# A change to a kernel

A Trainium2 kernel in raw Bass. Each change is traced through the code before it is run; then its result is given, and at the end why.

## The inputs

The reference program's inputs, by name, type and shape:

~~~text
L0_attn_x: float32 [1, 4096, 256]
L0_attn_w_in_local: float32 [768, 256]
L0_attn_b_in_local: float32 [768]
L0_attn_w_out_local: float32 [256, 256]
L0_attn_b_out_local: float32 [256]
L0_attn_w_in_global: float32 [768, 256]
L0_attn_b_in_global: float32 [768]
L0_attn_w_out_global: float32 [256, 256]
L0_attn_b_out_global: float32 [256]
L0_ffn_gate_weight: float32 [32, 256]
L0_ffn_e_score_correction_bias: float32 [32]
L0_ffn_experts_gate_up: float32 [32, 256, 256]
L0_ffn_experts_down: float32 [32, 256, 128]
L0_ffn_shared_gate_w: float32 [256, 256]
L0_ffn_shared_up_w: float32 [256, 256]
L0_ffn_shared_down_w: float32 [256, 256]
~~~

## The kernel

This version passes the check below. Parts that the changes do not touch are left out, as marked.

~~~python
from contextlib import ExitStack
import numpy as np
import concourse.bass as bass
from concourse import mybir
F32 = mybir.dt.float32
I32 = mybir.dt.int32
U32 = mybir.dt.uint32
ALU = mybir.AluOpType
ACT = mybir.ActivationFunctionType
X_AXIS = mybir.AxisListType.X
P = 128
D = 256
KC = D // P
T = 4096
NT = T // P
E = 32
I = 128
# ... lines 18 to 24 left out
SEG = 64
NSEG = T // SEG
HL, HDL = 8, 32
HG, HDG = 4, 64
# ... lines 29 to 31 left out
CAP = P + T
# ... lines 33 to 60 left out
class Steps:
    def __init__(self, eng, sem):
        self.eng, self.sem, self.base, self.n = eng, sem, 0, 0
    def rebase(self, base):
        self.base, self.n = base, 0
    def did(self, ins):
        ins.then_inc(self.sem, 1)
        self.n += 1
    def sync(self):
        self.eng.wait_ge(self.sem, self.base + self.n)
    def then(self, ins):
        self.did(ins)
        self.sync()
def build(nc, x_in, gate_t, gate_bias, wgu_in, wdn_in, wsg_in, wsu_in, wsd_in,
          wi_l, bi_l, wo_l, bo_l, wi_g, bi_g, wo_g, bo_g, out):
    ctx = ExitStack()
    with ctx:
        def sb(name, shape, dt=F32):
            return ctx.enter_context(nc.sbuf_tensor(name, shape, dt))
        def sem(name):
            return ctx.enter_context(nc.semaphore(name))
# ... lines 82 to 90 left out
        wol = sb("wol", [P, KC, D])
        wig = sb("wig", [P, KC, 3 * D])
        wog = sb("wog", [P, KC, D])
        bil = sb("bil", [P, 3 * KC])
        big = sb("big", [P, 3 * KC])
        bout = sb("bout", [P, 2, D])
        gbias = sb("gbias", [P, E])
        ident = sb("ident", [P, P])
        ones = sb("ones", [P, P])
        before = sb("before", [P, P])
        share_of = sb("share_of", [P, 2])
        share_rstd = sb("share_rstd", [P, NT, 2])
        minus_mean = sb("minus_mean", [P, NT, 2])
# ... lines 104 to 153 left out
        red = sb("red", [P, D])
        two_sums = [yb[:, 2 * j:2 * j + 2, :] for j in range(2)]
        third_sum = [red[:], sg[:].rearrange("p j i -> p (j i)")]
# ... lines 157 to 166 left out
        def share(*shape):
            n = int(np.prod(shape))
            v = flat[:, at[0]:at[0] + n]
            at[0] += n
# ... lines 171 to 178 stand in the diff
        ot = share(D)
        xn2t = [xbt[:], share(2, D)]
        def rows_t(n):
            return xn2t[n // 2 % 2][:, n % 2, :]
# ... lines 183 to 185 left out
        seg_v = flat[:, own_at + P:own_at + 3 * P]
        seg_ot = flat[:, own_at + 3 * P:own_at + 4 * P]
        seg_qk = yb[:, 0, :].rearrange("p (m s) -> p m s", m=4)
        seg_sub = yb[:, 1:3, :].rearrange("p a (h s) -> p (a h) s", h=HG)
        seg_pt = yb[:, 3, :].rearrange("p (h s) -> p h s", h=HG)
        seg_max = sb("seg_max", [NSEG, HG])
        seg_den = sb("seg_den", [NSEG, HG])
        seg_rden = sb("seg_rden", [NSEG, HG])
# ... lines 194 to 196 left out
        psum_ = sb("psum_", [P, HL])
        prob = sb("prob", [P, HL, SEG])
# ... lines 199 to 204 stand in the diff
        ps = ctx.enter_context(nc.psum_tensor("ps", [P, 8, 512], F32))
        ld_x = [sem(f"ld_x{k}") for k in range(3)]
# ... lines 207 to 259 left out
        class CombineSems:
            def __init__(self, n):
# ... lines 262 to 268 left out
                self.red = s("cb_red")
                self.part = s("cb_part")
                self.sum = s("cb_sum")
                self.out = s("cb_out")
        class SumSems:
            def __init__(self):
                s = lambda name: sem(f"{name}_0")
                self.ans = [[s(f"cs_ans{part}_{j}") for j in range(3)] for part in range(2)]
                self.four = s("cs_four")
                self.pair = s("cs_pair")
                self.own = s("cs_own")
                self.sum = s("cs_sum")
        R = [RouteSems(n) for n in range(2)]
        X = [ExpertSems(n) for n in range(2)]
        C0, C1 = SumSems(), CombineSems(1)
        m_w = sem("mean_weights")
        row_b = sem("row_biases")
        row_v = sem("row_vector")
        row_p = sem("row_tensor")
# ... lines 288 to 293 stand in the diff
        a_xts = sem("at_xts")
        a_qk = sem("at_qk")
        a_qks = sem("at_qks")
# ... lines 297 to 300 left out
        a_ex = sem("at_ex")
        a_pr = sem("at_prob")
        a_pt = sem("at_pt")
# ... lines 304 to 307 left out
        a_out = sem("at_out")
        a_x2 = sem("at_x2")
# ... lines 310 to 346 left out
        def sp_route(sp, s, more=None):
# ... lines 348 to 360 left out
        def sp_experts(sp, r, s):
# ... lines 362 to 366 left out
            def body(g, peeled):
                for q in range(4):
                    n = g * 4 + q
                    first = sp.value_load(itab[0:1, bass.ds(n + 2 * P, 1)], min_val=0, max_val=E * CAP - P)
                    if not peeled:
                        sp.wait_ge(s.tx, n - 3)
                        sp.wait_ge(s.pick, n * 2 - 6)
                    sp.dma_start(blk[:, q, :], rows_dram[bass.ds(first, P), :]).then_inc(s.ld[q], 16)
# ... lines 375 to 497 left out
        def pool_sum(pool, s):
            for i in range(NT):
                two = sums_of[i % 3][1]
                pool.wait_ge(s.ans[1][i % 3], 16 * (i // 3 + 1))
                pool.tensor_tensor(two[:, 0:D], two[:, 0:D], two[:, D:], ALU.add).then_inc(s.pair, 1)
        def pool_combine(pool, s):
            def body(i, j):
                for k, sums in enumerate((two_sums[j][:, 0, :], two_sums[j][:, 1, :], third_sum[j])):
                    pool.wait_ge(s.red, i * 2 + (1 if k < 2 else 2))
                    if k:
                        pool.wait_ge(s.part, i * 3 + k)
                    pool.sem_inc(ppassed, 1)
                    pool.tensor_tensor(xtile(i), xtile(i), sums, ALU.add).then_inc(s.part, 1)
            by_pairs(pool, NT, body)
        QK, HD, VO, RT = 4, 5, 6, 7
        T2, OUT = 0, HD
        V0 = D
        RK_ATTEND = 1
        AFTER_S = P
        LG0, RK0 = 2 * P, 2 * P + 2 * E
        def mm(out_, lhs, rhs, start=True, stop=True):
            return nc.tensor.matmul(out_, lhs, rhs, start=start, stop=stop)
# ... lines 520 to 533 left out
        def pe_route_rk(pe, s, p, bank):
# ... lines 535 to 538 left out
            mm(rk(2, 1), ones[:], sel[:, 1, :], start=False).then_inc(s.rk, 1)
# ... lines 540 to 566 left out
            def body(p, k):
                transposed(p + 1, 1 - k)
                positive(pe, s.rkr, p)
                pe_route_rk(pe, s, p, VO)
                for t in range(2):
                    pe_shared_dn(pe, s, p * 2 + t, t)
                gate_up(p + 1)
# ... lines 574 to 585 left out
        def pe_experts(pe, s):
# ... lines 587 to 594 left out
            def tx(n, q):
                pe.wait_ge(s.ld[q], 16 * (n // 4 + 1) if isinstance(n, int) else n * 4 + (16 - 4 * q))
# ... lines 597 to 599 left out
            def step(n, q, m=None):
# ... lines 601 to 613 left out
                if m is None or n >= 2:
# ... lines 615 to 617 left out
                    mm(ps[:, DN + j, 0:D], hbt[:, j, :], wdn[:, bass.ds(e2 * D, D)]).then_inc(s.d, 1)
                if m is None or 1 <= n < NB + 1:
                    pe.wait_ge(s.h, n)
                    pe.transpose(ps[:, HT + 1 - j, 0:P], hb[:, 1 - j, :], ident[:]).then_inc(s.ht, 1)
# ... lines 622 to 635 left out
        def pe_combine(pe, s):
            def gate_up(i, q):
                pe.wait_ge(s.xs[q], 16 * (i // 4 + 1) if isinstance(i, int) else i * 4 + (16 - 4 * q))
# ... lines 639 to 660 left out
        def pe_sum(pe, s):
            def body(i, q):
                j = i % 3
                four = sums_of[j][0]
                pe.wait_ge(s.ans[0][j], 16 * (i // 3 + 1))
                positive(pe, s.sum, i - 3)
                for k in range(4):
                    m = mm(ps[:, q, 0:D], ident[:], four[:, k * D:(k + 1) * D], start=(k == 0), stop=(k == 3))
                m.then_inc(s.four, 1)
            def mean(i):
                pe.wait_ge(m_w, i // 4 + 1)
                for c in range(KC):
                    m = mm(ps[:, MEANS, c * NSEG + 2 * i:c * NSEG + 2 * i + 2], xres[:, i, c * P:(c + 1) * P],
                           share_rstd[:, i, :])
                return m
            for i in range(NT):
# ... lines 677 to 748 stand in the diff
            for m_ in range(2):
                q = 2 * half + m_
                for c in range(KC):
                    m = mm(ps[:, bank, m_ * 2 * P:(m_ + 1) * 2 * P].rearrange("p (t q) -> p t q", t=2),
                           wil[:, c, q * P:(q + 1) * P], xn2t[k][:, :, c * P:(c + 1) * P],
                           start=(c == 0), stop=(c == KC - 1))
            m.then_inc(a_qk, 1)
        def pe_v(pe, i, n):
            positive(pe, a_vs, i)
            for g in range(2):
                for c in range(KC):
                    for half in range(2):
                        m = mm(ps[half * SEG:(half + 1) * SEG, VO, V0 + g * P:V0 + (g + 1) * P],
                               rows_t(n)[:, c * P + g * SEG:c * P + (g + 1) * SEG],
# ... lines 763 to 786 stand in the diff
            pe.sem_inc(a_passed, 1)
            for g in range(2):
                for r in range(4):
                    for half, bank in enumerate((HD, VO)):
                        keys, at_ = slice(half * SEG, (half + 1) * SEG), g * P + r * HDL
                        m = mm(ps[HDL * r:HDL * (r + 1), bank, g * SEG:(g + 1) * SEG],
                               vv[keys, j, at_:at_ + HDL], pt[keys, g * 4 + r, :])
            m.then_inc(a_o, 1)
        def pe_attend(pe, i, j, k, between):
            def turn(place):
# ... lines 797 to 803 stand in the diff
                        a, b = HDL * r, SEG * g
                        keys = slice(j * P + b, j * P + b + SEG)
                        m = mm(ps[b:b + SEG, r, c * SEG:(c + 1) * SEG], qt[k][a:a + HDL, c, keys],
                               kt[a:a + HDL, c, keys])
            m.then_inc(a_s, 1)
            turn("after scores")
            if exists(i - 1):
                pe_mix(pe, i - 1, 1 - j)
            if exists(i + 2 - j):
                pe_qk(pe, i + 4 - j, j, i, 1 - k)
            turn("after qk")
            if exists(i - 1):
                pe_out(pe, i - 1)
            turn("after out")
            if exists(i + 1):
                pe_v(pe, i + 1, 2 * k + j + 1)
            turn("after v")
            if exists(i + 4):
                pe_t2(pe, i + 4)
            turn("before prob")
            pe.wait_ge(a_pr, i + 1)
            if exists(i + 2 - j):
                pe.wait_ge(a_qks, i + 3)
            pe.sem_inc(a_passed, 1)
            for r in range(4):
                for g in range(2):
                    seg = slice(g * SEG, (g + 1) * SEG)
                    m = pe.transpose(ps[:, QK + g, r * SEG:(r + 1) * SEG],
# ... lines 832 to 838 stand in the diff
                        pe.wait_ge(s.ex, p - 1)
                    pe_route_t(pe, s, p * 2 - 2, 2 * (1 - k))
                def ranks():
                    if pair_exists(p - 2):
                        pe.wait_ge(a_ex, min(p * 2 + 2, NT) if isinstance(p, int) else p * 2 + 2)
                        pe_route_rk(pe, s, p - 2, RK_ATTEND)
                def second():
                    pe_route_lg(pe, s, p * 2 - 2, 2 * (1 - k))
                    pe_route_t(pe, s, p * 2 - 1, 2 * (1 - k) + 1)
                def before_prob():
                    ranks()
                    if pair_exists(p - 1):
                        second()
                odd = {}
                odd["before prob"] = before_prob
                if pair_exists(p - 1):
                    odd["after v"] = first
                    odd["last"] = lambda: pe_route_lg(pe, s, p * 2 - 1, 2 * (1 - k) + 1)
# ... lines 857 to 863 stand in the diff
                        pe_mix(pe, NT - 1, 1)
                        pe_out(pe, NT - 1)
                    ranks()
                    if pair_exists(p - 1):
# ... lines 868 to 878 stand in the diff
            act.wait_ge(s.xt, i + 1)
            if s is R[0]:
# ... lines 881 to 883 left out
            act.copy(xnt[:, j, :], ps[:, RT, 0:D]).then_inc(s.xts, 1)
# ... lines 885 to 889 left out
        def act_route_rows(act, s, p, k):
# ... lines 891 to 893 left out
            act.copy(rows[:, 2 * k:2 * k + 2, 0:D], xn[:, 2 * k:2 * k + 2, :]).then_inc(s.rx, 1)
# ... lines 895 to 905 left out
            def body(p, k):
                shared(p)
                transposed(p + 1, 1 - k)
                act_route_rows(act, s, p, k)
            transposed(0, 0)
            pairs_by_two(act, body, NT // 2)
        def act_experts(act, s):
            def xt_copy(n, j):
                act.wait_ge(s.tx, n + 1)
                positive(act, s.gu, n - 1)
                act.copy(xbt[:, j, :], ps[:, TX + j, 0:D]).then_inc(s.xt, 1)
            def step(n, j, m=None):
# ... lines 918 to 921 left out
                if m is None or n >= 1:
                    act.wait_ge(s.ht, n)
                    positive(act, s.d, n - 2)
                    act.copy(hbt[:, 1 - j, :], ps[:, HT + 1 - j, 0:P]).then_inc(s.hts, 1)
# ... lines 926 to 939 left out
            def body(i, j):
                act.wait_ge(s.gu, i + 1)
                positive(act, s.h, i - 1)
                act.activation(ssg[:, j, :], ps[:, j, 0:SI], ACT.Silu).then_inc(s.sg, 1)
            by_pairs(act, NT, body)
# ... lines 945 to 955 stand in the diff
            act.wait_ge(a_v, i + 1)
            positive(act, a_o, i - 1)
            act.copy(vv[:, j, :], ps[:, VO, V0:V0 + D]).then_inc(a_vs, 1)
        def act_qk(act, p, half, k, bank=QK):
            act.wait_ge(a_qk, p * 2 + 1 + half)
            positive(act, a_s, p * 2 - 2 + 2 * half)
            dst = kt if half else qt[k]
            for m_ in range(2):
                b = 2 * half + m_
                a = act.activation(dst[:, m_, :], ps[:, bank, m_ * 2 * P:(m_ + 1) * 2 * P], ACT.Identity,
                                   bias=bil[:, b:b + 1])
            a.then_inc(a_qks, 1)
        def act_heads(act, i):
            act.wait_ge(a_o, i + 1)
            positive(act, a_out, i)
            act.copy(ot.rearrange("p (c q) -> p c q", c=KC), ps[:, HD:VO + 1, 0:P]).then_inc(a_ots, 1)
# ... lines 972 to 981 stand in the diff
            act.copy(pt.rearrange("p (g r) q -> p g (r q)", g=2), ps[:, QK:QK + 2, 0:4 * SEG]).then_inc(a_pts, 1)
        def act_attend(act, i, p, j, k, between):
            def turn(place):
                if place in between:
                    between[place]()
            if exists(i - 1):
                act_prob(act, i - 1)
            turn("first")
# ... lines 990 to 992 left out
            for h in range(HL):
                r, c = h % 4, h // 4
                at_ = 2 * r + c
                a = act.activation(ssub[:, at_, :], ps[:, r, c * SEG:(c + 1) * SEG], ACT.Exp,
                                   bias=nmax[:, h:h + 1], scale=float(HDL) ** -0.5,
                                   accum_out=psum_[:, at_:at_ + 1])
            a.then_inc(a_ex, 1)
            turn("after exp")
# ... lines 1001 to 1004 left out
            turn("after v")
            if exists(i + 4):
                act_xt(act, i + 4, 2 * k + j)
            turn("last")
# ... lines 1009 to 1016 stand in the diff
                    odd["after v"] = lambda: act_route_xt(act, s, p * 2 - 2, 2 * (1 - k))
                def last():
                    if pair_exists(p - 1):
                        act_route_xt(act, s, p * 2 - 1, 2 * (1 - k) + 1)
                    if pair_exists(p - 2):
                        act_route_rows(act, s, p - 2, k)
                odd["last"] = last
                if pair_exists(p):
                    act_attend(act, p * 2, p, 0, k, even)
                    act_attend(act, p * 2 + 1, p, 1, k, odd)
                else:
                    act_route_ex(act, s, p - 2)
                    if p == NT // 2:
                        act_prob(act, NT - 1)
                        act_heads(act, NT - 1)
# ... lines 1032 to 1045 stand in the diff
            st.then(v.tensor_scalar(a, var, EPS, None, ALU.add))
            st.then(v.tensor_scalar(b.bitcast(I32), a.bitcast(I32), 1, None, ALU.arith_shift_right))
            st.then(v.tensor_scalar(y.bitcast(I32), b.bitcast(I32), -1.0, float(MAGIC), ALU.mult, ALU.add))
# ... lines 1049 to 1051 left out
        def newton(st, y, a, b, steps):
            v = nc.vector
            for _ in range(steps):
                st.then(v.tensor_tensor(b, y, y, ALU.mult))
                st.then(v.scalar_tensor_tensor(out=b, in0=b, scalar=-0.5, in1=a, op0=ALU.mult, op1=ALU.mult))
                st.then(v.scalar_tensor_tensor(out=y, in0=b, scalar=1.5, in1=y, op0=ALU.add, op1=ALU.mult))
        def xtile(i):
            return xres[:, bass.ds(i, 1), :].rearrange("p a d -> p (a d)")
        def mean_of(i):
            return mv[:, bass.ds(i, 1), 0:1].rearrange("p a b -> p (a b)")
        def v_statistics(v, st, i, n, steps=3):
            st.sync()
            v.sem_inc(vpassed, 1)
            for t in range(n):
                st.did(v.bn_stats(stats4[:, t, :], xtile(i + t)))
# ... lines 1067 to 1114 left out
        def v_route_ranks(v, st, s, p, bank):
# ... lines 1116 to 1118 left out
            v.tensor_tensor(base[:], ps[:, bank, RK0 + 2 * E:RK0 + 3 * E], base[:], ALU.add).then_inc(s.rkr, 1)
# ... lines 1120 to 1145 left out
        def v_pairs(v, st, body, last, steps, rest=2):
# ... lines 1147 to 1159 left out
        def v_route(v, st, s):
            st.then(v.tensor_copy(base[:], iota_cap[:]))
            def statistics(p):
                if pair_exists(p):
                    v_statistics(v, st, p * 2, 4)
# ... lines 1165 to 1170 left out
            def add_shared(p):
                for t in range(2):
                    v.wait_ge(s.sh_d, p * 2 + t + 1)
                    v.scalar_tensor_tensor(out=xtile(p * 2 + t), in0=ps[:, SHARED_DN + t, 0:D], scalar=HALF,
                                           in1=xtile(p * 2 + t), op0=ALU.mult, op1=ALU.add).then_inc(s.sh_x, 1)
            def body(p, k):
                if pair_exists(p + 1):
                    v_norm(v, s, p + 1, 1 - k, 2 - 2 * k)
                v_route_groups(v, st, s, p)
                v_route_six(v, st, s, p)
                hidden(p)
                v_route_ranks(v, st, s, p, VO)
                v_route_weights(v, st, s, p, k)
                v_route_slots(v, st, s, p, k)
                add_shared(p)
                if isinstance(p, int) and p < 2:
                    v.wait_ge(ld_x[p + 1], 16)
                if k == 0:
                    statistics(p + 2)
# ... lines 1190 to 1231 left out
        def v_experts(v, st, s):
            start = st.base + st.n
            st.rebase(start)
            def pick(n, q):
                v.wait_ge(s.ld[q], 16 * (n // 4 + 1) if isinstance(n, int) else n * 4 + (16 - 4 * q))
# ... lines 1237 to 1274 left out
        def v_sum(v, st, s):
            def own(i):
                v.wait_ge(s.pair, i + 1)
                v.tensor_tensor(xtile(i), sums_of[i % 3][1][:, 0:D], xtile(i), ALU.add).then_inc(s.own, 1)
            def stats_of(i):
                v.wait_ge(s.sum, i + 1)
# ... lines 1281 to 1287 left out
            def roots(g, turn):
                a, b = newt[:, 0, 0:4], newt[:, 1, 0:4]
                if turn == 0:
                    st.sync()
                    st.did(v.tensor_copy(mv[:, bass.ds(g * 4, 4), :], mv4[:]))
                    seed(st, mv4[:, :, 1], rstd4[:], a, b)
                else:
                    newton(st, rstd4[:], a, b, 1)
                    if turn == 3:
                        four = slice(g * 4, g * 4 + 4)
                        st.did(v.tensor_copy(rstd[:, four], rstd4[:]))
                        st.then(v.tensor_tensor(share_rstd[:, four, :],
                                                share_of[:].unsqueeze(1).to_broadcast([P, 4, 2]),
                                                rstd4[:].unsqueeze(2).to_broadcast([P, 4, 2]), ALU.mult))
                        v.scalar_tensor_tensor(out=minus_mean[:, four, :], in0=share_rstd[:, four, :], scalar=-1.0,
                                               in1=mv[:, four, 0:1].to_broadcast([P, 4, 2]),
                                               op0=ALU.mult, op1=ALU.mult).then_inc(m_w, 1)
            def final(i, q):
                v.wait_ge(s.own, i + 1)
                v.wait_ge(s.four, i + 1)
                v.tensor_tensor(xtile(i), ps[:, q, 0:D], xtile(i), ALU.add).then_inc(s.sum, 1)
            def body(g, q):
                i = g * 4 + q
                done, turn = (g - 1, q - 1) if q else (g - 2, 3)
                if exists(i):
# ... lines 1313 to 1333 stand in the diff
            for k, b in enumerate((bil, big)):
                for c in range(KC):
                    v.tensor_copy(bvb[:, k * KC + c, :],
                                  b[:, 2 * KC + c:2 * KC + c + 1].to_broadcast([P, NSEG])).then_inc(row_b, 1)
# ... lines 1338 to 1349 stand in the diff
                positive(v, s.d, i - 1)
                v.tensor_tensor(hsh[:, j, :], ssg[:, j, :], ps[:, j, SI:2 * SI], ALU.mult).then_inc(s.h, 1)
            def final(i, q):
                v.wait_ge(s.part, i * 3 + 3)
                v.wait_ge(s.d, i + 1)
                v.scalar_tensor_tensor(out=xtile(i), in0=ps[:, 2 + q, 0:D], scalar=HALF, in1=xtile(i),
                                       op0=ALU.mult, op1=ALU.add).then_inc(s.sum, 1)
            def body(i, q):
                j = q % 2
                if exists(i + 1):
                    hidden(i + 1, 1 - j)
                v.wait_ge(s.ans[0][j], 16 + visits(i, j, 2, 16))
                positive(v, s.part, i * 3 - 4)
                a = ans[:, j, :].rearrange("p (k d) -> p k d", k=TOPK)
                v.tensor_tensor(two_sums[j], a[:, 0:2, :], a[:, 2:4, :], ALU.add).then_inc(s.red, 1)
                v.wait_ge(s.ans[1][j], 16 + visits(i, j, 2, 16))
                positive(v, s.part, i * 3 - 3)
                v.tensor_tensor(third_sum[j], a[:, 4, :], a[:, 5, :], ALU.add).then_inc(s.red, 1)
                if exists(i - 1):
                    final(i - 1, (q + 3) % 4)
# ... lines 1370 to 1375 left out
            for q in range(4):
                body(NT - 4 + q, q)
# ... lines 1378 to 1416 stand in the diff
                            ALU.subtract, ALU.mult).then_inc(a_xn, 1)
        def v_out(v, i):
            v.wait_ge(a_out, i + 1)
            v.tensor_tensor(xtile(i), ps[:, OUT, D:2 * D], xtile(i), ALU.add).then_inc(a_x2, 1)
        def v_attend(v, st, i, between):
            def turn(place):
                if place in between:
                    between[place]()
            v.wait_ge(a_s, i + 1)
            sview = ps[:, 0:4, 0:2 * SEG].rearrange("p r (c k) -> p r c k", c=2)
            mview = smax[:].rearrange("p (c r) -> p r c", c=2)
            st.then(v.tensor_reduce(mview, sview, X_AXIS, ALU.max))
            v.tensor_scalar(nmax[:], smax[:], -float(HDL) ** -0.5, None, ALU.mult).then_inc(a_max, 1)
# ... lines 1430 to 1435 stand in the diff
            v.tensor_tensor(prob[:], ssub, rden[:].unsqueeze(2).to_broadcast([P, HL, SEG]),
                            ALU.mult).then_inc(a_pr, 1)
            turn("after prob")
# ... lines 1439 to 1445 stand in the diff
                    v.wait_ge(a_x2, p * 2)
                    v_statistics(v, st, p * 2 - 2, 2, 1)
# ... lines 1448 to 1451 left out
                if pair_exists(p - 1):
                    even["last"] = statistics
                if pair_exists(p - 2):
                    even["after max"] = lambda: v_route_groups(v, st, s, p - 2)
                    odd["after prob"] = lambda: v_route_ranks(v, st, s, p - 2, RK_ATTEND)
# ... lines 1457 to 1459 left out
                    odd["last"] = slots
                def middle():
                    if pair_exists(p - 1):
                        normed()
                    if pair_exists(p - 2):
# ... lines 1465 to 1477 stand in the diff
                else:
                    v_route_groups(v, st, s, p - 2)
                    v_route_six(v, st, s, p - 2)
                    if p == NT // 2:
                        v_out(v, NT - 1)
                        statistics()
                        normed()
                    v_route_ranks(v, st, s, p - 2, RK_ATTEND)
# ... lines 1486 to 1496 stand in the diff
        def _(sp):
            load_inputs(sp)
            def more(p):
                if isinstance(p, int):
                    load_dense(sp)
                load_experts(sp, p)
            sp_route(sp, R[0], more)
            sp_experts(sp, R[0], X[0])
            sp_sum(sp, X[0], C0)
            sp_route(sp, R[1])
            sp_experts(sp, R[1], X[1])
            sp_combine(sp, X[1], C1, R[1])
        @block.gpsimd
        def _(pool):
            make_consts(pool)
            pool_route_fours(pool, R[0])
            pool_experts(pool, X[0])
            pool_sum(pool, C0)
            pool_route_paced(pool, R[1])
# ... lines 1516 to 1518 left out
        def _(pe):
            pe.wait_ge(consts, N_CONST)
            pe.wait_ge(ld_gate, 32)
            pe_route(pe, R[0])
            pe.wait_ge(ld_small, N_SMALL)
# ... lines 1524 to 1531 stand in the diff
        @block.scalar
        def _(act):
            act.wait_ge(consts, N_CONST)
            act.activation(sg[:, 0, 0:1], ones[:, 0:1], ACT.Exp)
            act_route(act, R[0])
# ... lines 1537 to 1539 left out
            act_pass_b(act, R[1])
            act_experts(act, X[1])
            act_combine(act, C1)
            for k in range(4):
                n = NT // 4
                act.wait_ge(C1.sum, (k + 1) * n)
# ... lines 1546 to 1549 left out
        def _(v):
            st = Steps(v, vstep)
            v.wait_ge(consts, N_CONST)
# ... lines 1553 to 1560 stand in the diff
def kernel(L0_attn_x, L0_attn_w_in_local, L0_attn_b_in_local, L0_attn_w_out_local, L0_attn_b_out_local,
           L0_attn_w_in_global, L0_attn_b_in_global, L0_attn_w_out_global, L0_attn_b_out_global,
# ... lines 1563 to 1591 left out
~~~

## The check

Each version is built for the chip and then run in the instruction-level simulator with its race detector on. The run must end, and the outputs must be finite and agree with the reference within bounds. A version can fail by a data race, a semaphore race, a deadlock, NaN or inf, wrong values, a read of memory that it has not written, or a refusal by the build. The simulator fills memory that was never written with NaN and refuses most reads of bytes that still belong to an earlier tile.

## Change 1, to the kernel above

~~~diff
--- before.py
+++ after.py
@@ -171,8 +171,8 @@
             if len(shape) == 2:
                 v = v.rearrange("p (a b) -> p a b", a=shape[0])
             return v
-        xn2 = share(D)
-        kt = share(2, 2 * P)
+        xn2 = sb("xn2", [P, D])[:]
+        kt = sb("kt", [P, 2, 2 * P])[:]
         qt = [t[:].rearrange("p j s -> p (j s)").rearrange("p (m n) -> p m n", m=2) for t in (hsh, ssg)]
         ssub = share(HL, SEG)
         pt = share(HL, SEG)
@@ -199,6 +199,7 @@
         rden = sb("rden", [P, HL])
         selt = sb("selt", [NSEG, P])
         glob = sb("glob", [NSEG, D])
+        late = [sb(f"late{t}", [NSEG, P]) for t in range(2)]
         sums_of = [(ans[:, 0, 0:4 * D], ans[:, 0, 4 * D:]), (ans[:, 1, 0:4 * D], ans[:, 1, 4 * D:]),
                    (yb[:].rearrange("p k d -> p (k d)"), vv[:].rearrange("p k d -> p (k d)"))]
         bvb = hsh[:].rearrange("p j s -> p (j s)")[:, 0:2 * KC * NSEG].rearrange("p (k s) -> p k s", k=2 * KC)
@@ -288,6 +289,8 @@
         g_v = sem("glob_vector")
         g_p = sem("glob_tensor")
         g_a = sem("glob_scalar")
+        late_s = sem("late_select")
+        late_p = sem("late_product")
         a_xn = sem("at_xn")
         a_passed = sem("at_passed")
         a_xt = sem("at_xt")
@@ -677,72 +680,84 @@
                 body(i, i % 4)
                 if i >= 10:
                     mean(i - 10)
+                if i in (13, 15):
+                    pe_t2(pe, (i - 13) // 2, EARLY, (i - 13) // 2 * D)
+                if i == 18:
+                    pe_qk(pe, 2, 0, 0, 0)
+                if i == 21:
+                    pe_qk(pe, 2, 1, 0, 0, FIRST_K)
             mean(NT - 10)
             mean(NT - 9)
-            pe_t2(pe, 0)
-            pe_t2(pe, 1)
-            pe_qk(pe, 2, 0, 0, 0)
-            pe_qk(pe, 2, 1, 0, 0, FIRST_K)
+            pe.wait_ge(a_qks, 2)
             pe_v(pe, 0, 0)
             for i in range(NT - 8, NT - 4):
                 mean(i)
-            pe.wait_ge(m_w, NT // 4)
-            mm(ps[:, G2, 0:NSEG], ones[:], minus_mean[:].rearrange("p n g -> p (n g)")).then_inc(g_p, 1)
-            for i in range(NT - 4, NT):
-                m = mean(i)
-            m.then_inc(g_p, 1)
             pe_t2(pe, 2)
-        MEANS, G1, G2 = 5, 5, 7
-        FIRST_K = 1
+            def last_means():
+                pe.wait_ge(m_w, NT // 4)
+                pe.wait_ge(a_xts, 4)
+                mm(ps[:, EARLY, 0:NSEG], ones[:], minus_mean[:].rearrange("p n g -> p (n g)")).then_inc(g_p, 1)
+                for i in range(NT - 4, NT):
+                    m = mean(i)
+                m.then_inc(g_p, 1)
+            return last_means
+        MEANS, EARLY, GL, GS0 = 5, 7, 7, 2
+        GAT = 2 * P
+        FIRST_K = VO
         def pe_row(pe):
             pe.wait_ge(row_v, 1)
             for c in range(KC):
-                mm(ps[0:NSEG, G2, 0:D], bvb[:, c, :], wol[:, c, :], start=(c == 0), stop=False)
-                m = mm(ps[0:NSEG, G2, 0:D], bvb[:, KC + c, :], wog[:, c, :], start=False, stop=(c == KC - 1))
+                mm(ps[0:NSEG, GL, 0:D], bvb[:, c, :], wol[:, c, :], start=(c == 0), stop=False)
+                m = mm(ps[0:NSEG, GL, 0:D], bvb[:, KC + c, :], wog[:, c, :], start=False, stop=(c == KC - 1))
             m.then_inc(row_p, 1)
         def pe_seg_qkv(pe):
             xg = lambda c: seg_t[:, c * NSEG:(c + 1) * NSEG]
             pe.wait_ge(g_v, 1)
             for m_ in range(4):
                 for c in range(KC):
-                    m = mm(ps[:, G2, m_ * NSEG:(m_ + 1) * NSEG], wig[:, c, m_ * P:(m_ + 1) * P], xg(c),
+                    m = mm(ps[:, GL, m_ * NSEG:(m_ + 1) * NSEG], wig[:, c, m_ * P:(m_ + 1) * P], xg(c),
                            start=(c == 0), stop=(c == KC - 1))
-            m.then_inc(g_p, 1)
             for c in range(KC):
-                m = mm(ps[0:NSEG, G1, D:2 * D], xg(c), wig[:, c, 2 * D:3 * D], start=(c == 0), stop=(c == KC - 1))
+                m = mm(ps[0:NSEG, GL, D:2 * D], xg(c), wig[:, c, 2 * D:3 * D], start=(c == 0), stop=(c == KC - 1))
             m.then_inc(g_p, 1)
         def pe_seg_scores(pe):
-            pe.wait_ge(g_v, 2)
-            pe.wait_ge(g_a, 1)
+            pe.wait_ge(g_v, 3)
+            pe.wait_ge(a_ex, 2)
             for h in range(HG):
                 r, c = HDG * (h % 2), h // 2
-                m = mm(ps[0:NSEG, (G1, G2)[h % 2], c * NSEG:(c + 1) * NSEG], seg_qk[r:r + HDG, c, :],
+                m = mm(ps[0:NSEG, GS0 + h % 2, GAT + c * NSEG:GAT + (c + 1) * NSEG], seg_qk[r:r + HDG, c, :],
                        seg_qk[r:r + HDG, 2 + c, :])
             m.then_inc(g_p, 1)
         def pe_seg_prob(pe):
-            pe.wait_ge(g_a, 2)
+            pe.wait_ge(g_a, 1)
             for h in range(HG):
-                m = pe.transpose(ps[0:NSEG, G2, h * NSEG:(h + 1) * NSEG], seg_sub[0:NSEG, h, :],
+                m = pe.transpose(ps[0:NSEG, GL, h * NSEG:(h + 1) * NSEG], seg_sub[0:NSEG, h, :],
                                  ident[0:NSEG, 0:NSEG])
             m.then_inc(g_p, 1)
         def pe_seg_mix(pe):
-            pe.wait_ge(g_v, 4)
+            pe.wait_ge(g_v, 5)
             for h in range(HG):
-                m = mm(ps[0:NSEG, G1, h * HDG:(h + 1) * HDG], seg_pt[0:NSEG, h, :],
+                m = mm(ps[0:NSEG, GL, D + h * HDG:D + (h + 1) * HDG], seg_pt[0:NSEG, h, :],
                        seg_v[0:NSEG, h * HDG:(h + 1) * HDG])
             m.then_inc(g_p, 1)
         def pe_seg_turn(pe):
-            pe.wait_ge(g_v, 5)
+            pe.wait_ge(g_v, 6)
             for c in range(KC):
-                m = pe.transpose(ps[:, G2, c * NSEG:(c + 1) * NSEG], red[0:NSEG, c * P:(c + 1) * P],
+                m = pe.transpose(ps[:, GL, c * NSEG:(c + 1) * NSEG], red[0:NSEG, c * P:(c + 1) * P],
                                  ident[0:NSEG, 0:NSEG])
             m.then_inc(g_p, 1)
         def pe_seg_out(pe):
-            pe.wait_ge(g_v, 6)
+            pe.wait_ge(g_v, 7)
             for c in range(KC):
-                m = mm(ps[0:NSEG, G2, D:2 * D], seg_ot[:, c * NSEG:(c + 1) * NSEG], wog[:, c, :],
+                m = mm(ps[0:NSEG, GL, D:2 * D], seg_ot[:, c * NSEG:(c + 1) * NSEG], wog[:, c, :],
                        start=(c == 0), stop=(c == KC - 1))
             m.then_inc(g_p, 1)
+        def pe_late(pe):
+            pe.wait_ge(g_v, 8)
+            pe.wait_ge(late_s, 2)
+            for t in range(2):
+                m = mm(ps[:, GL, t * D:(t + 1) * D], late[t][:], glob[:])
+            m.then_inc(late_p, 1)
         def pe_qk(pe, n, half, done, k, bank=QK):
             pe.wait_ge(a_xts, n)
             positive(pe, a_pts, done)
@@ -763,24 +778,27 @@
                                wil[:, c, 2 * D + half * P:2 * D + (half + 1) * P],
                                start=(c == 0), stop=(c == KC - 1))
             m.then_inc(a_v, 1)
-        def pe_t2(pe, i):
+        def pe_t2(pe, i, bank=T2, at_=AFTER_S):
             pe.wait_ge(a_xn, i + 1)
             positive(pe, a_ex, i - 3)
             positive(pe, a_xts, i)
             for c in range(KC):
-                m = pe.transpose(ps[:, T2, AFTER_S + c * P:AFTER_S + (c + 1) * P],
-                                 xn2[:, c * P:(c + 1) * P], ident[:])
+                m = pe.transpose(ps[:, bank, at_ + c * P:at_ + (c + 1) * P], xn2[:, c * P:(c + 1) * P], ident[:])
             m.then_inc(a_xt, 1)
         def pe_out(pe, i):
             pe.wait_ge(a_ots, i + 1)
             positive(pe, a_x2, i)
+            first = isinstance(i, int) and i < 2
             for c in range(KC):
-                mm(ps[:, OUT, D:2 * D], ot[:, c * P:(c + 1) * P], wol[:, c, :],
-                   start=(c == 0), stop=False)
+                m = mm(ps[:, OUT, D:2 * D], ot[:, c * P:(c + 1) * P], wol[:, c, :],
+                       start=(c == 0), stop=first and c == KC - 1)
             pe.wait_ge(a_sel, i + 1)
-            if isinstance(i, int) and i == 0:
-                pe.wait_ge(g_v, 7)
-            mm(ps[:, OUT, D:2 * D], selt[:], glob[:], start=False, stop=True).then_inc(a_out, 1)
+            if first:
+                m.then_inc(a_out, 1)
+            else:
+                if isinstance(i, int) and i == 2:
+                    pe.wait_ge(g_v, 8)
+                mm(ps[:, OUT, D:2 * D], selt[:], glob[:], start=False, stop=True).then_inc(a_out, 1)
         def pe_mix(pe, i, j):
             pe.wait_ge(a_pts, i + 1)
             pe.wait_ge(a_vs, i + 1)
@@ -797,7 +815,13 @@
                 if place in between:
                     between[place]()
             pe.wait_ge(a_qks, i + 2 - j)
-            pe.wait_ge(a_xts, min(i + 4, NT) if isinstance(i, int) else i + 4)
+            if isinstance(i, int) and i == 0:
+                pe.wait_ge(a_xts, 3)
+                pe.wait_ge(C0.sum, NT)
+            else:
+                pe.wait_ge(a_xts, min(i + 4, NT) if isinstance(i, int) else i + 4)
+            if isinstance(i, int) and i == 2:
+                pe.wait_ge(g_v, 4)
             for c in range(2):
                 for g in range(2):
                     for r in range(4):
@@ -832,7 +856,7 @@
                                      prob[seg, 2 * r:2 * r + 2, :].rearrange("p h k -> p (h k)"), ident[seg, seg])
             m.then_inc(a_pt, 1)
             turn("last")
-        def pe_pass_b(pe, s):
+        def pe_pass_b(pe, s, last_means):
             def body(p, k):
                 def first():
                     if pair_exists(p - 2):
@@ -857,7 +881,12 @@
                 if pair_exists(p - 3):
                     pe.wait_ge(s.rkr, p - 2)
                 if pair_exists(p):
-                    pe_attend(pe, p * 2, 0, k, beside_first if isinstance(p, int) and p == 0 else {})
+                    even = {}
+                    if isinstance(p, int) and p < 2:
+                        even, more = beside[2 * p], beside[2 * p + 1]
+                        odd = {place: (lambda a=odd.get(place), b=more.get(place): [f() for f in (a, b) if f])
+                               for place in ("after scores", "after qk", "after v", "before prob", "last")}
+                    pe_attend(pe, p * 2, 0, k, even)
                     pe_attend(pe, p * 2 + 1, 1, k, odd)
                 else:
                     if p == NT // 2:
@@ -868,11 +897,12 @@
                         first()
                         second()
                         odd["last"]()
-            beside_first = {"after scores": lambda: pe_seg_scores(pe), "after qk": lambda: pe_seg_prob(pe),
-                            "after v": lambda: pe_seg_mix(pe), "before prob": lambda: pe_seg_turn(pe),
-                            "last": lambda: pe_seg_out(pe)}
-            pe_seg_qkv(pe)
-            pe_t2(pe, 3)
+            beside = [{"after scores": lambda: pe_t2(pe, 3, EARLY, 0), "after qk": last_means,
+                       "before prob": lambda: pe.wait_ge(g_v, 1)},
+                      {"after scores": lambda: pe_seg_qkv(pe), "before prob": lambda: pe_seg_scores(pe)},
+                      {"after scores": lambda: pe_seg_prob(pe), "after qk": lambda: pe_seg_mix(pe),
+                       "after v": lambda: pe_seg_turn(pe), "before prob": lambda: pe_seg_out(pe),
+                       "last": lambda: pe_late(pe)}, {}]
             pairs_by_two(pe, body, NT // 2 + 2)
         def act_route_xt(act, s, i, q):
             j = q % 2
@@ -945,11 +975,13 @@
         def act_exp_table(act, x):
             act.wait_ge(x.h, NB)
             act.activation(sg[:, 0, 0:1], ones[:, 0:1], ACT.Exp)
-        def act_seg_v(act):
-            act.wait_ge(g_p, 4)
-            act.copy(seg_v[0:NSEG, :], ps[0:NSEG, G1, D:2 * D]).then_inc(g_a, 1)
+        def act_late(act):
+            for t in range(2):
+                act.copy(late[t][:].rearrange("s (g t) -> s g t", g=2),
+                         ident[0:NSEG, 2 * t:2 * t + 2].unsqueeze(2).to_broadcast([NSEG, 2, SEG])
+                         ).then_inc(late_s, 1)
         def act_seg_exp(act):
-            act.wait_ge(g_v, 3)
+            act.wait_ge(g_v, 4)
             act.activation(seg_sub[0:NSEG, 0:HG, :], seg_sub[0:NSEG, HG:2 * HG, :], ACT.Exp,
                            scale=float(HDG) ** -0.5).then_inc(g_a, 1)
         def act_v(act, i, j):
@@ -972,10 +1004,10 @@
             act.copy(selt[:].rearrange("s (g t) -> s g t", g=2),
                      ident[0:NSEG, bass.ds(i * 2, 2)].unsqueeze(2).to_broadcast([NSEG, 2, SEG])
                      ).then_inc(a_sel, 1)
-        def act_xt(act, i, n):
+        def act_xt(act, i, n, bank=T2, at_=AFTER_S):
             act.wait_ge(a_xt, i + 1)
             positive(act, a_v, i - 3)
-            act.copy(rows_t(n), ps[:, T2, AFTER_S:AFTER_S + D]).then_inc(a_xts, 1)
+            act.copy(rows_t(n), ps[:, bank, at_:at_ + D]).then_inc(a_xts, 1)
         def act_prob(act, i):
             act.wait_ge(a_pt, i + 1)
             positive(act, a_o, i)
@@ -1009,8 +1041,8 @@
         def act_pass_b(act, s):
             def body(p, k):
                 even, odd = {}, {}
-                if isinstance(p, int) and p == 0:
-                    even["after exp"] = lambda: act_seg_exp(act)
+                if isinstance(p, int) and p == 1:
+                    even["first"] = lambda: act_seg_exp(act)
                 if pair_exists(p - 2):
                     even["first"] = lambda: act_route_ex(act, s, p - 2)
                 if pair_exists(p - 1):
@@ -1032,14 +1064,15 @@
                         for t in range(2):
                             act_route_xt(act, s, p * 2 - 2 + t, 2 * (1 - k) + t)
                     act_route_rows(act, s, p - 2, k)
-            act_xt(act, 0, 0)
-            act_xt(act, 1, 1)
+            act_late(act)
+            act_xt(act, 0, 0, EARLY, 0)
+            act_xt(act, 1, 1, EARLY, D)
             act_qk(act, 0, 0, 0)
             act_qk(act, 0, 1, 0, FIRST_K)
+            act.wait_ge(C0.own, NT - 2)
             act_v(act, 0, 0)
             act_xt(act, 2, 2)
-            act_seg_v(act)
-            act_xt(act, 3, 3)
+            act_xt(act, 3, 3, EARLY, 0)
             pairs_by_two(act, body, NT // 2 + 2)
         def inverse_root(st, var, y, a, b, steps=3):
             v = nc.vector
@@ -1313,21 +1346,21 @@
                     if exists(i - 2):
                         stats_of(i - 2)
                     own(i)
-                    if i == NT - 1:
-                        v.wait_ge(s.four, NT - 1)
-                        v_xn2(v, 0)
+                    if i in (12, 14):
+                        v_xn2(v, (i - 12) // 2)
                     if exists(i - 2):
                         finish_stats((q + 2) % 4)
                     if exists(i - 1):
                         final(i - 1, (q + 3) % 4)
                 elif i == NT:
+                    v_xn2(v, 2)
                     stats_of(NT - 2)
                     finish_stats(2)
                 if 0 <= done < NT // 4:
                     roots(done, turn)
                 if i == NT:
                     final(NT - 1, 3)
-                    v_xn2(v, 1)
+                    v_xn2(v, 3)
                     stats_of(NT - 1)
                     finish_stats(3)
             v.wait_ge(ld_small, N_SMALL)
@@ -1338,12 +1371,16 @@
             v.wait_ge(row_b, 2 * KC)
             v.sem_inc(row_v, 1)
             v.wait_ge(row_p, 1)
-            st.then(v.tensor_tensor(glob[:], ps[0:NSEG, G2, 0:D], bout[0:NSEG, 0, :], ALU.add))
+            st.then(v.tensor_tensor(glob[:], ps[0:NSEG, GL, 0:D], bout[0:NSEG, 0, :], ALU.add))
             st.did(v.tensor_tensor(glob[:], glob[:], bout[0:NSEG, 1, :], ALU.add))
-            for g in range(NT // 4 + 1):
+            for g in range(NT // 4):
                 for q in range(4):
                     body(g, q)
-            body(NT // 4 + 1, 0)
+            body(NT // 4, 0)
+            def last_roots():
+                for turn in range(4):
+                    roots(NT // 4 - 1, turn)
+            return last_roots
         def v_combine(v, st, s):
             def hidden(i, j):
                 v.wait_ge(s.sg, i + 1)
@@ -1378,39 +1415,45 @@
             final(NT - 1, 3)
         def v_seg_means(v, st):
             v.wait_ge(g_p, 1)
-            st.then(v.tensor_copy(seg_v[:, 0:NSEG], ps[:, G2, 0:NSEG]))
+            st.then(v.tensor_copy(seg_v[:, 0:NSEG], ps[:, EARLY, 0:NSEG]))
             v.wait_ge(g_p, 2)
             v.tensor_tensor(seg_t.rearrange("p (c s) -> p c s", c=KC),
                             ps[:, MEANS, 0:KC * NSEG].rearrange("p (c s) -> p c s", c=KC),
                             seg_v[:, 0:NSEG].unsqueeze(1).to_broadcast([P, KC, NSEG]), ALU.add).then_inc(g_v, 1)
-        def v_seg_qk(v):
+        def v_seg_qkv(v):
             v.wait_ge(g_p, 3)
-            v.tensor_tensor(seg_qk, ps[:, G2, 0:4 * NSEG].rearrange("p (m t) -> p m t", m=4),
+            v.tensor_tensor(seg_qk, ps[:, GL, 0:4 * NSEG].rearrange("p (m t) -> p m t", m=4),
                             big[:, 0:4].unsqueeze(2).to_broadcast([P, 4, NSEG]), ALU.add).then_inc(g_v, 1)
+            v.tensor_copy(seg_v[0:NSEG, :], ps[0:NSEG, GL, D:2 * D]).then_inc(g_v, 1)
         def v_seg_scores(v, st):
-            v.wait_ge(g_p, 5)
-            sview = ps[0:NSEG, G1:G2 + 1:G2 - G1, 0:2 * NSEG].rearrange("p r (c k) -> p r c k", c=2)
+            v.wait_ge(g_p, 4)
+            sview = ps[0:NSEG, GS0:GS0 + 2, GAT:GAT + 2 * NSEG].rearrange("p r (c k) -> p r c k", c=2)
             mview = seg_max[:].rearrange("p (c r) -> p r c", c=2)
             st.then(v.tensor_reduce(mview, sview, X_AXIS, ALU.max))
             v.tensor_tensor(seg_sub[0:NSEG, HG:2 * HG, :].rearrange("p (c r) k -> p r c k", c=2), sview,
                             mview.unsqueeze(3).to_broadcast([NSEG, 2, 2, NSEG]), ALU.subtract).then_inc(g_v, 1)
         def v_seg_prob(v, st):
-            v.wait_ge(g_p, 6)
+            v.wait_ge(g_p, 5)
             v.tensor_copy(seg_pt[0:NSEG, :, :],
-                          ps[0:NSEG, G2, 0:HG * NSEG].rearrange("p (h q) -> p h q", h=HG)).then_inc(g_v, 1)
+                          ps[0:NSEG, GL, 0:HG * NSEG].rearrange("p (h q) -> p h q", h=HG)).then_inc(g_v, 1)
             st.then(v.tensor_reduce(seg_den[:], seg_sub[0:NSEG, 0:HG, :], X_AXIS, ALU.add))
             st.then(v.reciprocal(seg_rden[:], seg_den[:]))
         def v_seg_mix(v):
-            v.wait_ge(g_p, 7)
+            v.wait_ge(g_p, 6)
             v.tensor_tensor(red[0:NSEG, :].rearrange("p (h d) -> p h d", h=HG),
-                            ps[0:NSEG, G1, 0:D].rearrange("p (h d) -> p h d", h=HG),
+                            ps[0:NSEG, GL, D:2 * D].rearrange("p (h d) -> p h d", h=HG),
                             seg_rden[:].unsqueeze(2).to_broadcast([NSEG, HG, HDG]), ALU.mult).then_inc(g_v, 1)
         def v_seg_turn(v):
+            v.wait_ge(g_p, 7)
+            v.tensor_copy(seg_ot, ps[:, GL, 0:KC * NSEG]).then_inc(g_v, 1)
+        def v_seg_out(v):
             v.wait_ge(g_p, 8)
-            v.tensor_copy(seg_ot, ps[:, G2, 0:KC * NSEG]).then_inc(g_v, 1)
-        def v_seg_out(v):
-            v.wait_ge(g_p, 9)
-            v.tensor_tensor(glob[:], ps[0:NSEG, G2, D:2 * D], glob[:], ALU.add).then_inc(g_v, 1)
+            v.tensor_tensor(glob[:], ps[0:NSEG, GL, D:2 * D], glob[:], ALU.add).then_inc(g_v, 1)
+        def v_late(v, st):
+            v.wait_ge(late_p, 1)
+            v.wait_ge(a_x2, 2)
+            for t in range(2):
+                st.did(v.tensor_tensor(xtile(t), ps[:, GL, t * D:(t + 1) * D], xtile(t), ALU.add))
         def v_xn2(v, i):
             positive(v, a_xt, i)
             v.tensor_scalar(xn2, xtile(i), mean_of(i), rstd[:, bass.ds(i, 1)],
@@ -1430,6 +1473,7 @@
             turn("after max")
             if exists(i - 1):
                 v_out(v, i - 1)
+            turn("after out")
             v.wait_ge(a_ex, i + 1)
             positive(v, a_pt, i)
             st.then(v.reciprocal(rden[:], psum_[:]))
@@ -1439,7 +1483,7 @@
             if exists(i + 5):
                 v_xn2(v, i + 5)
             turn("last")
-        def v_pass_b(v, st, s):
+        def v_pass_b(v, st, s, last_roots):
             def body(p, k):
                 even, odd = {}, {}
                 def statistics():
@@ -1465,13 +1509,22 @@
                         v_route_six(v, st, s, p - 2)
                 odd["after max"] = middle
                 if isinstance(p, int) and p == 0:
-                    def prob_and_mix():
-                        v_seg_prob(v, st)
-                        v_seg_mix(v)
-                    even["after max"] = lambda: v_seg_scores(v, st)
-                    even["after prob"] = prob_and_mix
-                    even["last"] = lambda: v_seg_turn(v)
-                    odd["after max"] = lambda: v_seg_out(v)
+                    def roots_and_rows():
+                        last_roots()
+                        v_xn2(v, 4)
+                    even["after max"] = roots_and_rows
+                    even["after out"] = lambda: v_seg_means(v, st)
+                    odd["after max"] = lambda: v_seg_qkv(v)
+                    odd["after prob"] = lambda: v_seg_scores(v, st)
+                if isinstance(p, int) and p == 1:
+                    def out_and_late():
+                        v_seg_out(v)
+                        v_late(v, st)
+                        statistics()
+                    even["after max"] = lambda: v_seg_prob(v, st)
+                    even["after out"] = lambda: v_seg_mix(v)
+                    even["after prob"] = lambda: v_seg_turn(v)
+                    even["last"] = out_and_late
                 if pair_exists(p):
                     v_attend(v, st, p * 2, even)
                     v_attend(v, st, p * 2 + 1, odd)
@@ -1486,11 +1539,6 @@
                     v_route_weights(v, st, s, p - 2, k)
                     v_route_slots(v, st, s, p - 2, k)
             st.then(v.tensor_copy(base[:], iota_cap[:]))
-            v_seg_means(v, st)
-            v_xn2(v, 2)
-            v_seg_qk(v)
-            v_xn2(v, 3)
-            v_xn2(v, 4)
             v_pairs(v, st, body, NT // 2 + 2, 2 * (ROUTE_STEPS + 16 + 4), rest=4)
         out_tiles = out.rearrange("b (n p) d -> p (b n) d", p=P)
         @block.sync
@@ -1524,8 +1572,8 @@
             pe_table(pe, X[0])
             pe_experts_run(pe, X[0])
             pe_row(pe)
-            pe_sum(pe, C0)
-            pe_pass_b(pe, R[1])
+            last_means = pe_sum(pe, C0)
+            pe_pass_b(pe, R[1], last_means)
             pe_table(pe, X[1])
             pe_experts_run(pe, X[1])
             pe_combine(pe, C1)
@@ -1553,8 +1601,8 @@
             v_route(v, st, R[0])
             v_table(v, st, R[0], X[0])
             v_experts(v, st, X[0])
-            v_sum(v, st, C0)
-            v_pass_b(v, st, R[1])
+            last_roots = v_sum(v, st, C0)
+            v_pass_b(v, st, R[1], last_roots)
             v_table(v, st, R[1], X[1])
             v_experts(v, st, X[1])
             v_combine(v, st, C1)
~~~

### Trace

**Step 1, the diff in order.**
- `xn2`, `kt` leave `flat` for tensors of their own; later `share` offsets drop by 768 elements. `late[0..1]` [64,128] is new.
- New semaphores `late_s`, `late_p`.
- `pe_sum`: `pe_t2(0/1)` at i=13, 15 into bank 7; `pe_qk` at i=18 (bank 4) and 21 (bank 6); `last_means` is returned.
- Segment PE code: bank 7 (`GL`) and banks 2, 3 at column 256; renumbered `g_v`, `g_p`, `g_a`; new `pe_late`.
- `pe_t2`, `act_xt` take bank and column; `pe_out` skips `glob` for i<2.
- `pe_attend`: new waits at i=0 and 2; `beside` spreads segment work over attends 0 to 2.
- ACT: `act_late` replaces `act_seg_v`; `act_seg_exp` moves to attend 2; `C0.own` wait.
- Vector: `v_xn2` calls move, `last_roots`, `v_seg_qkv`, `v_late`, turn "after out".
- Callers pass `last_means`, `last_roots`.

**Step 2, semaphore numbers.** Vector raises `g_v`: means 1, qk 2, v 3, scores 4, prob 5, mix 6, turn 7, out 8. Waits: `pe_seg_qkv` 1, scores 3, exp 4, `pe_seg_mix` 5, turn 6, out 7, late 8. PE raises `g_p`: minus-mean 1, means 2, qkv 3 (one increment was dropped), scores 4, prob 5, mix 6, turn 7, out 8; the Vector waits are 1, 2, 3, 4, 5, 6, 7, 8. `g_a` has one increment, and `pe_seg_prob` waits 1. All agree.

**Step 3, early transposes.** Is `rstd` ready for `v_xn2(0)` at i=12? Group 0's `roots(0,3)` runs at g=2, q=0, i=8, with `st.then` after the `rstd` copy. Yes. PE at i=13 waits `a_xn` 1, Vector body 12, which needs only `s.four` up to 12. At i=15 `pe_t2(1)` writes bank 7 columns 256:512; could ACT still read columns 0:256? `positive(pe, a_xts, i)` waits `a_xts` 1, so no bank conflict. `xn2` reuse: `positive(v, a_xt, i)`. The earlier reader of bank 7, Vector's `glob` add, uses `st.then` before body 0. `act_xt(0)` writes `xbt`; the expert matmuls precede the transpose on PE, and the PE page states that matmuls complete in order.

**Step 4, early qk.** `pe_qk` waits `a_xts` 2. Bank 4 and bank 6 lie outside `pe_sum`'s q=0..3 and MEANS=5. Bank 6 is reused by `pe_v(0)`: `pe.wait_ge(a_qks, 2)` stands before it. `qt[0]` is `hsh`, aliased with `bvb`; `pe_row` finished earlier on PE.

**Step 5, aliases with the sum buffers.** `vv` is the tail of `sums_of[2]`, last used at i=29, so own count 30 = NT-2, which is the `act.wait_ge(C0.own, NT - 2)` before `act_v`. `flat`'s definition is left out. If it lies over `ans`, the early users would collide, yet those are `xn2` and `kt`, now outside it. The next `flat` writer is `act_xt(2)`: `a_xt` 3, behind PE's four(31) and `a_xn` 3, which follows `final(30)` with `s.own` 31. `rows_t(3)` follows `v_xn2(3)`, after `final(31)` with `s.own` 32.

**Step 6, end of the sum.** Body i=32: `v_xn2(2)` waits `a_xt` 2, then `roots(6,3)` gives `m_w` 7, then `final(31)`, `v_xn2(3)` waiting `a_xt` 3. PE: `mean(22)` needs `m_w` 6 (i=28), mean(24..27) needs 7, then `pe_t2(2)` needs `a_xn` 3. No cycle. `pe_t2(2)` writes bank 0, whose last reader `final(28)` ran in body 29.

**Step 7, attend 0.** Scores write banks 0..3: `a_xts` 3 frees bank 0, `C0.sum` NT frees bank 3. `pe_t2(3)` goes to bank 7; `pe_qk(4)` waits `a_xts` 4, which `act_xt(3)` gives from ACT's prologue. `last_means` waits `m_w` 8: Vector gives it in "after max", needing only `a_s` 1, already issued. Bank 7 is free by `a_xts` 4. Prob transposes go to `QK + g`, banks 4 and 5, and bank 5 holds the means. Does something hold PE back? "before prob" has `pe.wait_ge(g_v, 1)`, raised by the final read of MEANS. Vector reaches it in "after out", before `a_pr`, needing `g_p` 2 only. `v_xn2(4)` waits `a_xt` 4; `pe_t2(4)` waits `a_xn` 5 and `a_ex` 1. No circle.

**Step 8, attend 1.** `pe_seg_qkv` fills bank 7 after `g_v` 1; `v_seg_qkv` reads it, and the next PE write there waits `g_a` 1, behind `g_v` 4. `pe_seg_scores` waits `a_ex` 2, so ACT is off banks 2, 3. Heads 0, 2 take row tile 0 and bank 2; heads 1, 3 take row tile 64 and bank 3: row tiles never share a bank. Vector reads them after `a_pr` 2; PE's next scores wait `g_v` 4 at i=2.

**Step 9, attend 2.** ACT "first" waits `g_v` 4, given in Vector's attend 1. PE: seg_prob, mix (5), `pe_out(1)`, turn (6; Vector reaches it after `v_out(1)`), out (7; Vector gives it after `a_pr` 3, which PE has not to feed), then a_pr, late (8). Vector's "last" waits `g_p` 8 and `late_p`. `v_xn2(7)` between needs `a_xt` 7, from `pe_t2(6)`, before "before prob". It flows.

**Step 10, late rows.** `late[t]` copies `ident[:, 2t:2t+2]` as `selt` would for tiles 0 and 1; out [128,256] twice fills bank 7. `glob` is final at `g_v` 8. `v_late` waits `a_x2` 2, and `statistics` begins with `st.sync()`, so tiles 0 and 1 are complete before routing. `pe_out(2)` waits `g_v` 8. Bank 7 is also `RT`: the first `pe_route_t` comes in attend 3 and needs rows normed by Vector after `v_late`. Its printed lines omit that wait.

**Step 11, `pe_out` for i<2.** `m.then_inc(a_out, 1)` is attached after a later wait was emitted, so `a_out` 1 no longer implies `a_sel` 1. `selt` is not read then. PE still waits `a_sel` before it issues the later `a_pt` that `act_prob` awaits, so ACT's rewrites stay ordered if the copy sits after it; the call place is left out.

**Step 12, dictionaries and peeling.** `odd` is rebuilt with default arguments, so no late binding; "after v", "before prob" and "last" of p=1 are kept. `even["last"]` at p=1 is replaced, but `out_and_late` calls `statistics()`. p=1 must be an int: `pair_exists(p - 3)` needs peeling; `pairs_by_two` is left out.

**Step 13, space and operands.** Growth is 1+2+1 = 4 KiB per partition; the total cannot be formed. The seg_v copy moves to Vector, PSUM to SBUF, legal.

**Step 14, weighing.** No fault was found. The riskiest access is the prob transpose into bank 5 over the unread means, closed by `pe.wait_ge(g_v, 1)`. Remaining risk: SBUF space and unseen waits. The forecast is that the version will pass.

Verdict before the run: it passes the check (chance of passing: 79 in 100).

### Result

The version passed the check. It also gave the right result on a Trainium2 chip.

## Why change 1 passed

A near version failed with a data race:

~~~text
PsumBankConflict: PSUM bank conflict (core 0): DVE READ(ps) and the earlier PE WRITE(ps) both use PSUM bank 5, partitions 0-31, and nothing orders them: the earlier instruction is PE instruction #2105 and engine DVE is only synchronized with PE instructions through #2097.
Prior Instruction I-2735 :  PE Matmult out=[dt.float32@ps_set+2752:[[4096, 128], [1, 64]]] in=[dt.float32@ident_set+8256:[[128, 64], [1, 64]], dt.float32@prob_set+33152:[[512, 64], [1, 128]]] start_tensor_calc=True stop_tensor_calc=True is_transpose=True tile_size=(64, 128) tile_position=(64, 0)  update:S[at_pt]++1
[cut]
~~~

From that version to this one:

~~~diff
--- before.py
+++ after.py
@@ -898,5 +898,6 @@
                         second()
                         odd["last"]()
-            beside = [{"after scores": lambda: pe_t2(pe, 3, EARLY, 0), "before prob": last_means},
+            beside = [{"after scores": lambda: pe_t2(pe, 3, EARLY, 0), "after qk": last_means,
+                       "before prob": lambda: pe.wait_ge(g_v, 1)},
                       {"after scores": lambda: pe_seg_qkv(pe), "before prob": lambda: pe_seg_scores(pe)},
                       {"after scores": lambda: pe_seg_prob(pe), "after qk": lambda: pe_seg_mix(pe),
@@ -1513,5 +1514,5 @@
                         v_xn2(v, 4)
                     even["after max"] = roots_and_rows
-                    even["after prob"] = lambda: v_seg_means(v, st)
+                    even["after out"] = lambda: v_seg_means(v, st)
                     odd["after max"] = lambda: v_seg_qkv(v)
                     odd["after prob"] = lambda: v_seg_scores(v, st)
~~~

The easiest break was bank 5. `MEANS` is 5, and attend 0's prob transposes write `QK + g`, banks 4 and 5. `last_means` leaves the means there until `v_seg_means` reads them.

The near version issued `last_means` at "before prob" and read the means at Vector's "after prob", behind the `a_pr` increment. That increment lets PE start transposing, so nothing held PE back until the read was done. The message names this pair: a DVE read of bank 5 against PE's transpose of `prob`, output `ps_set+2752`, which is 5 × 512 + 192 (g = 1, r = 3).

This version moves the read to "after out", ahead of `a_pr`, and adds `"before prob": lambda: pe.wait_ge(g_v, 1)`. `g_v` 1 is raised by the last read of `MEANS`. The wait closes no circle: the read needs `g_p` 2, and `last_means`, now at "after qk", gives that earlier on PE; its `m_w` 8 comes from Vector's "after max".

The rule is in the PSUM page: two engines may not touch one bank and quadrant together. The check enforces it, as the message shows. No chip run of the near version is shown; by that page the collision would be real there whenever the two accesses met in time.

The trace in hindsight. Step 7 decided it: it asked what holds PE off the unread means and closed it with `g_v` 1, the very wait that the near version lacked; step 14 ranked that access riskiest.

Step 9 is false where it says of `a_pr` 3 "which PE has not to feed": it needs `a_ex` 3, hence PE's `a_s` 3, and `a_pt` 2. Both are issued earlier on PE, so its conclusion stands.

Steps 5 (`flat`), 10 (`pe_route_t`), 11 (place of the `selt` copy), 12 (`pairs_by_two`) and 13 (space total) rested on left-out lines. The pass settles that the build found space and the simulator met no fault there; the chip run gave the right result.

To carry over. When a reader of a PSUM bank is moved among another engine's stages, check that the bank's next writer waits, directly or through another engine, on an increment made by that reader itself, by a later compute instruction or drain of its engine, or by an instruction that its engine issues after it has waited for the read or drained, not only on one that its engine issues before the read.
